# Rescheduling of the projection, transposition and weight-quantisation work across the engines of the attention phase

A Trainium2 kernel in raw Bass, reviewed for correctness before it was run.

## The reference

~~~python
import numpy as np
import jax
import jax.numpy as jnp
def _softmax(x, axis=-1):
    return jax.nn.softmax(x, axis=axis)
def _gelu(x):
    return jax.nn.gelu(x, approximate=True)
def _silu(x):
    return jax.nn.silu(x)
def _sigmoid(x):
    return jax.nn.sigmoid(x)
def _layernorm(x, axis=-1, eps=1e-05):
    m = jnp.mean(x, axis=axis, keepdims=True)
    v = jnp.var(x, axis=axis, keepdims=True)
    return (x - m) / jnp.sqrt(v + eps)
def _scatter_add(tgt, idx, src, axis=0):
    return tgt.at[idx].add(src)
def _segment_sum(src, seg, n):
    return jax.ops.segment_sum(src, seg, n)
kernel_name = 'mk_adaln_ffn_d1_seqx_r4_7fd389'
def setup_inputs(seed: int=0):
    np.random.seed(seed)
    _w = jnp.asarray
    def _rec_inputs():
        import jax
        import jax.numpy as jnp
        _rk = jax.random.key(seed)
        x = 7.22e-05 + 1 * jax.random.normal(jax.random.fold_in(_rk, 1), (16, 256, 512), jnp.float32)
        _lenS = 256 - jax.random.randint(jax.random.fold_in(_rk, 7), (16,), 0, max(1, 256 // 4) + 1, jnp.int32)
        _lenS2 = 256 - jax.random.randint(jax.random.fold_in(_rk, 8), (16,), 0, max(1, 256 // 4) + 1, jnp.int32)
        cond_2048 = jax.random.bernoulli(jax.random.fold_in(_rk, 11), 0.8975, (16, 512)).astype(jnp.float32)
        return (x, cond_2048)
    x, cond_2048 = _rec_inputs()
    def _L0_cond_setup():
        import jax, jax.numpy as jnp
        import numpy as np
        import math
        D_MODEL = 256
        NUM_HEAD = 16
        NEG_INF = -1e+30
        key = jax.random.key(seed)
        k_x, k_m, k_q, k_k, k_v = jax.random.split(key, 5)
        B, C, T = (4, D_MODEL, 512)
        x = jax.random.normal(k_x, (B, C, T), dtype=jnp.float32)
        mask = (jax.random.uniform(k_m, (B, T)) < 0.9).astype(jnp.float32)
        limit = math.sqrt(6.0 / (C + C))
        Wq = jax.random.uniform(k_q, (C, C), minval=-limit, maxval=limit, dtype=jnp.float32)
        Wk = jax.random.uniform(k_k, (C, C), minval=-limit, maxval=limit, dtype=jnp.float32)
        Wv = jax.random.uniform(k_v, (C, C), minval=-limit, maxval=limit, dtype=jnp.float32)
        b = jnp.zeros((1,), dtype=jnp.float32)
        return {'x': x, 'mask': mask, 'Wq': Wq, 'Wk': Wk, 'Wv': Wv, 'b': b}
    _L0_cond_all = _L0_cond_setup()
    _L0_cond_in = {k: v for k, v in _L0_cond_all.items() if k in ('Wq', 'Wk', 'Wv', 'b')}
    del _L0_cond_all
    def _L0_ffn_setup():
        import jax, jax.numpy as jnp
        import numpy as np
        GROUP_SIZE = 64
        def ternary_quant(w_fp32, g=GROUP_SIZE):
            w = w_fp32.astype(jnp.bfloat16)
            w_g = w.reshape(-1, g)
            scale = jnp.clip(jnp.mean(jnp.abs(w_g), axis=-1, keepdims=True), 1e-08, None)
            q = jnp.clip(jnp.round(w_g / scale), -1, 1)
            w_hat = (q * scale).reshape(w.shape)
            return w + jax.lax.stop_gradient(w_hat - w)
        def rms_norm(x):
            eps = jnp.finfo(x.dtype).eps.astype(jnp.float32)
            xf = x.astype(jnp.float32)
            inv = jax.lax.rsqrt(jnp.mean(xf * xf, axis=-1, keepdims=True) + eps)
            return (xf * inv).astype(x.dtype)
        key = jax.random.key(seed)
        k1, k2, k3 = jax.random.split(key, 3)
        B, S, D = (2, 512, 512)
        H = 4 * D
        x = jax.random.normal(k1, (B, S, D), dtype=jnp.float32).astype(jnp.bfloat16)
        w_gate_up = jax.random.normal(k2, (2 * H, D), dtype=jnp.float32) * 0.02
        w_proj = jax.random.normal(k3, (D, H), dtype=jnp.float32) * 0.02
        return {'x': x, 'w_gate_up': w_gate_up, 'w_proj': w_proj}
    _L0_ffn_all = _L0_ffn_setup()
    _L0_ffn_in = {k: v for k, v in _L0_ffn_all.items() if k in ('w_gate_up', 'w_proj')}
    del _L0_ffn_all
    return {'x': x, 'cond_2048': cond_2048, 'L0_cond_Wq': _L0_cond_in['Wq'], 'L0_cond_Wk': _L0_cond_in['Wk'], 'L0_cond_Wv': _L0_cond_in['Wv'], 'L0_cond_b': _L0_cond_in['b'], 'L0_ffn_w_gate_up': _L0_ffn_in['w_gate_up'], 'L0_ffn_w_proj': _L0_ffn_in['w_proj']}
def reference(x, cond_2048, L0_cond_Wq, L0_cond_Wk, L0_cond_Wv, L0_cond_b, L0_ffn_w_gate_up, L0_ffn_w_proj):
    import jax
    import jax.numpy as jnp
    def _L0_cond_ref(x, mask, Wq, Wk, Wv, b):
        import jax, jax.numpy as jnp
        import numpy as np
        import math
        D_MODEL = 256
        NUM_HEAD = 16
        NEG_INF = -1e+30
        B, C, T = x.shape
        H = NUM_HEAD
        Dh = C // H
        def proj(W):
            y = jnp.einsum('oc,bct->bto', W, x)
            return y.reshape(B, T, H, Dh).transpose(0, 2, 1, 3)
        Q, K, V = (proj(Wq), proj(Wk), proj(Wv))
        att = jnp.einsum('bhqd,bhkd->bhqk', Q, K) * (1.0 / math.sqrt(Dh))
        att = att + b[0]
        m = mask[:, None, None, :]
        att = att * m + (1.0 - m) * NEG_INF
        att = jax.nn.softmax(att, axis=-1)
        y = jnp.einsum('bhqk,bhkd->bhqd', att, V)
        y = y.transpose(0, 2, 1, 3).reshape(B, T, C)
        return y.transpose(0, 2, 1)
    def _L0_ffn_ref(x, w_gate_up, w_proj):
        import jax, jax.numpy as jnp
        import numpy as np
        GROUP_SIZE = 64
        def ternary_quant(w_fp32, g=GROUP_SIZE):
            w = w_fp32.astype(jnp.bfloat16)
            w_g = w.reshape(-1, g)
            scale = jnp.clip(jnp.mean(jnp.abs(w_g), axis=-1, keepdims=True), 1e-08, None)
            q = jnp.clip(jnp.round(w_g / scale), -1, 1)
            w_hat = (q * scale).reshape(w.shape)
            return w + jax.lax.stop_gradient(w_hat - w)
        def rms_norm(x):
            eps = jnp.finfo(x.dtype).eps.astype(jnp.float32)
            xf = x.astype(jnp.float32)
            inv = jax.lax.rsqrt(jnp.mean(xf * xf, axis=-1, keepdims=True) + eps)
            return (xf * inv).astype(x.dtype)
        wq_gu = ternary_quant(w_gate_up)
        gu = jnp.einsum('bsd,hd->bsh', x, wq_gu)
        gate, up = jnp.split(gu, 2, axis=-1)
        h = jax.nn.silu(gate) * up
        hn = rms_norm(h)
        wq_p = ternary_quant(w_proj)
        return jnp.einsum('bsh,dh->bsd', hn, wq_p)
    x = x + _L0_ffn_ref(_L0_cond_ref(x, cond_2048, L0_cond_Wq, L0_cond_Wk, L0_cond_Wv, L0_cond_b), L0_ffn_w_gate_up, L0_ffn_w_proj)
    return x
_drawn_inputs = setup_inputs
def setup_inputs(seed=0):
    import zlib
    import numpy as np
    out = dict(_drawn_inputs(seed))
    spreads = {}
    factors = {}
    for name, (base, spread) in spreads.items():
        noise = np.random.default_rng([zlib.crc32(name.encode()), seed]).standard_normal(out[name].shape)
        drawn = base * np.exp(spread * noise) if base else spread * noise
        out[name] = jnp.asarray(drawn.astype(out[name].dtype))
    for name, factor in factors.items():
        out[name] = (out[name] * factor).astype(out[name].dtype)
    return out
~~~

## The kernel before

This version passed the check below.

Parts that the change does not touch are left out, as marked.

~~~python
from contextlib import ExitStack
import concourse.bass as bass
from concourse import mybir
F32 = mybir.dt.float32
F32R = mybir.dt.float32r
BF16 = mybir.dt.bfloat16
ALU = mybir.AluOpType
ACT = mybir.ActivationFunctionType
AX = mybir.AxisListType
P = 128
NB, C, T = 16, 256, 512
NH, DH = 16, 16
GH = 4
NG = NH // GH
CT, TT = C // P, T // P
UNITS = 2 * TT
AV_LAG = 4
FF, D = 2048, 512
FT, KT = FF // P, D // P
QUANT = 64
NEG_INF = -1e30
SCALE = 1.0 / DH ** 0.5
RMS_EPS = 1.1920928955078125e-07
MIN_SCALE = 1.0011717677116394e-08
ROUND_UP = 257.0 / 512.0
Q_PART = (0, 0, 0, 1, 1, 2)
K_PART = (0, 1, 2, 0, 1, 0)
NPROD = len(Q_PART)
ROW_BIAS = NPROD * DH
ROW_MAX = ROW_BIAS + 3
ROWS = ROW_MAX + 3
SHIFT = 2.0 ** 20
CHUNKS = 3
WG = T // QUANT
def wait(eng, sem, value, passed=None):
    if isinstance(value, int) and value <= 0:
        return
    eng.wait_ge(sem, value)
    if passed is not None and not isinstance(value, int):
        eng.sem_inc(passed, 1)
def attention(nc, x, mask, wq, wk, wv, b, w_gate_up, w_proj, parts_d, bias_d, y_d, wgu_d, wp_d):
    with ExitStack() as ctx:
        def sb(name, shape, dt=F32):
            return ctx.enter_context(nc.sbuf_tensor(name, shape, dt))
        def sem(name):
            return ctx.enter_context(nc.semaphore(name))
# ... lines 47 to 81 left out
        sc_ps = [ctx.enter_context(nc.psum_tensor(f"sc_ps{i}", [P, 2, T], F32)) for i in range(2)]
        mx_ps = [ctx.enter_context(nc.psum_tensor(f"mx_ps{i}", [P, T], F32)) for i in range(2)]
        av_ps = ctx.enter_context(nc.psum_tensor("av_ps", [P, T], F32))
        misc = ctx.enter_context(nc.psum_tensor("misc", [P, T], F32))
# ... lines 86 to 102 left out
        parts_out = [sem("parts_out0"), sem("parts_out1")]
        qkx_in = [sem("qkx_in0"), sem("qkx_in1")]
        v_ready = sem("v_ready")
        v_copied = sem("v_copied")
        max_scored = sem("max_scored")
        max_done = sem("max_done")
        max_turned = sem("max_turned")
        max_copied = sem("max_copied")
        max_step = sem("max_step")
        max_split = sem("max_split")
        max_in = sem("max_in")
        scored = sem("scored")
        exp_done = sem("exp_done")
        av_done = sem("av_done")
        av_copied = sem("av_copied")
        y_turned = sem("y_turned")
        y_recip = sem("y_recip")
        y_done = sem("y_done")
        y_out = sem("y_out")
        misc_free = sem("misc_free")
        sp_passed = sem("sp_passed")
        pool_passed = sem("pool_passed")
        wf_in = sem("wf_in")
        w_cast = sem("w_cast")
        w_sum = sem("w_sum")
        w_scale = sem("w_scale")
        w_limit = sem("w_limit")
        w_big = sem("w_big")
        w_step = sem("w_step")
        w_quant = sem("w_quant")
        w_out = sem("w_out")
        CAST_AT = [UNITS + 1, UNITS + 4, UNITS + 5,
                   2 * UNITS + 1, 2 * UNITS + 4, 2 * UNITS + 5, 2 * UNITS + 6, 2 * UNITS + 7, 3 * UNITS]
        SUM_AT = [UNITS + 6, 2 * UNITS + 6, 3 * UNITS + 2]
        def tasks(first, last):
            out = []
            for st in range(NG):
                if not (first and st == 0):
                    out.append((st, 1 if st else 3, "max", st - 1))
                if not last:
                    if st == 0:
                        out += [(st, 1, "qk", 0), (st, 5, "qk", 1), (st, 7, "qk", 2)]
                    if st == 1:
                        out += [(st, 3, "qk", 3)]
                    if st == 3:
                        out += [(st, 5, "v", 0), (st, 7, "v", 1)]
                if not first:
                    if st == 2:
                        out += [(st, 4, "y", 0), (st, 6, "y", 1)]
                    if st == 3:
                        out += [(st, 0, "y", 2), (st, 2, "y", 3)]
            return sorted(out, key=lambda t: (t[0], t[1]))
        def bodies(eng, body):
            body(0, 0, 0, True, False)
            with eng.Fori(0, (NB - 2) // 2) as n:
                body(2 * n + 1, n, 1, False, False)
                body(2 * n + 2, n + 1, 0, False, False)
            body(NB - 1, NB // 2 - 1, 1, False, True)
        block = ctx.enter_context(nc.Block())
        @block.sync
        def _(sp):
            sp.dma_start(xs[:, 0, :, :], x[0].rearrange("(k p) t -> p k t", p=P)).then_inc(x_in[0], 16)
            for i, w in enumerate((wq, wk, wv)):
                sp.dma_start(w_nat[:, i, :, :], w.rearrange("(k p) c -> p k c", p=P)).then_inc(weights_in, 16)
            sp.dma_start(mask_b[:, 0, :], mask[0:1, :].broadcast_to([P, T])).then_inc(mask_in[0], 16)
            sp.dma_start(mask_all[:, :], mask).then_inc(const_in, 16)
            sp.dma_start(b_col[:, :], bass.AP(b.tensor, b.offset, [[0, NB], [1, 1]])).then_inc(const_in, 16)
            def load_x(batch, par):
                sp.dma_start(xs[:, par, :, :], x[batch].rearrange("(k p) t -> p k t", p=P)).then_inc(x_in[par], 16)
                sp.dma_start(mask_b[:, par, :], mask[bass.ds(batch, 1), :].broadcast_to([P, T])).then_inc(mask_in[par], 16)
            def load_w(batch):
                for c in range(2):
                    sp.dma_start(wf[:, c, :], w_gate_up.rearrange("(n c p) d -> n c p d", c=2, p=P)[batch, c]).then_inc(wf_in, 16)
                sp.dma_start(wf[:, 2, :], w_proj.rearrange("(n r) (q d) -> n (r q) d", n=NB, d=T)[batch]).then_inc(wf_in, 16)
            sp.wait_ge(fills, 1)
            for par in range(2):
                for dst, row in ((qx, ROW_BIAS), (kx, ROW_MAX)):
                    sp.dma_start(dst[row:row + 3, par, :, :],
                                 shift_row[:, :].unsqueeze(1).broadcast_to([3, NH, T])).then_inc(shift_in, 16)
            load_x(1, 1)
            def store_parts(batch, par, i):
                tile = 4 * batch + i
                wait(sp, qk_split, tile + 1, sp_passed)
                sp.dma_start(parts_d[par, i // 2, :, P * (i % 2):P * (i % 2) + P, :].rearrange("s c t -> c s t"),
                             parts[:, i % 2, :, :]).then_inc(parts_out[i % 2], 16)
            def load_qkx(batch, par):
                for i in range(2):
                    wait(sp, parts_out[i], 32 * batch + 32, sp_passed)
                for side, (dst, order) in enumerate(((qx, Q_PART), (kx, K_PART))):
                    for g in range(NPROD):
                        sp.dma_start(dst[DH * g:DH * g + DH, par, :, :],
                                     parts_d[par, side, order[g]].rearrange("(h d) t -> d h t", d=DH)).then_inc(qkx_in[par], 16)
                sp.dma_start(kx[ROW_BIAS:ROW_BIAS + 3, par, :, :],
                             bias_d[batch].unsqueeze(1).broadcast_to([3, NH, T])).then_inc(qkx_in[par], 16)
            def load_max(group, par, g):
                wait(sp, max_split, group + 1, sp_passed)
                for i in range(3):
                    sp.dma_start(qx[ROW_MAX + i:ROW_MAX + i + 1, par, GH * g:GH * g + GH, :],
                                 max_p[:, i, :]).then_inc(max_in, 16)
            for i in range(4):
                store_parts(0, 0, i)
            load_w(0)
            sp.wait_ge(bias_step, 5)
            sp.dma_start(bias_d, bias_p[:, :, :]).then_inc(bias_stored, 16)
            sp.wait_ge(bias_stored, 16)
            load_qkx(0, 0)
            def body(batch, uses, par, first, last):
                group = 4 * batch
                if not first:
                    load_max(group - 1, 1 - par, NG - 1)
                if not isinstance(batch, int) or batch + 2 < NB:
                    wait(sp, v_ready, 2 * batch + 2, sp_passed)
                    load_x(batch + 2, par)
                if not last:
                    for i in (0, 1, 2):
                        store_parts(batch + 1, 1 - par, i)
                load_max(group, par, 0)
                if not last:
                    store_parts(batch + 1, 1 - par, 3)
                load_max(group + 1, par, 1)
                if not last:
                    wait(sp, scored, UNITS * group, sp_passed)
                    load_qkx(batch + 1, 1 - par)
                load_max(group + 2, par, 2)
                if not first:
                    wait(sp, y_done, 4 * batch, sp_passed)
                    sp.dma_start(y_d[batch - 1].rearrange("(k p) c -> p k c", p=P), y_s[:, :, :]).then_inc(y_out, 16)
                wait(sp, w_quant, CHUNKS * batch + CHUNKS, sp_passed)
                for c in range(2):
                    sp.dma_start(wgu_d.rearrange("(n c p) d -> n c p d", c=2, p=P)[batch, c], wq2[:, c, :]).then_inc(w_out, 16)
                sp.dma_start(wp_d.rearrange("(n r) (q d) -> n (r q) d", n=NB, d=T)[batch], wq2[:, 2, :]).then_inc(w_out, 16)
                if not last:
                    load_w(batch + 1)
            body(0, 0, 0, True, False)
            with sp.Fori(0, (NB - 4) // 2) as n:
                body(2 * n + 1, n, 1, False, False)
                body(2 * n + 2, n + 1, 0, False, False)
            body(NB - 3, NB // 2 - 2, 1, False, False)
            body(NB - 2, NB // 2 - 1, 0, False, False)
            body(NB - 1, NB // 2 - 1, 1, False, True)
            load_max(4 * NB - 1, 1, NG - 1)
            sp.wait_ge(y_done, 4 * NB)
            sp.dma_start(y_d[NB - 1].rearrange("(k p) c -> p k c", p=P), y_s[:, :, :]).then_inc(y_out, 16)
            sp.wait_ge(y_out, 16 * NB)
            sp.wait_ge(w_out, 16 * CHUNKS * NB)
        @block.gpsimd
        def _(pool):
# ... lines 250 to 253 left out
            def split_qk(batch, i):
# ... lines 255 to 264 left out
                wait(pool, qk_split, tile + 1)
            def split_max(group):
                wait(pool, max_copied, group + 1, pool_passed)
                wait(pool, max_in, 48 * group, pool_passed)
# ... lines 269 to 274 left out
                pool.tensor_tensor(max_p[:, 2, :], max_r[:, 0, :], max_p[:, 1, :], ALU.subtract).then_inc(max_split, 1)
                wait(pool, max_split, group + 1, pool_passed)
            def weights(batch, c):
                n = CHUNKS * batch + c
                wait(pool, w_big, n + 1, pool_passed)
                if c == 0:
                    wait(pool, w_out, 16 * CHUNKS * batch, pool_passed)
                v3 = [t[:, c, :].rearrange("p (g q) -> p g q", q=QUANT) for t in (wq1, wq2)]
                scale = wscale[:, c, :].unsqueeze(2).broadcast_to([P, WG, QUANT])
                pool.tensor_tensor(wq1[:, c, :], wbig[:, c, :], wsign[:, c, :], ALU.mult).then_inc(w_step, 1)
                wait(pool, w_step, 3 * n + 1)
                pool.tensor_tensor(v3[1], v3[0], scale, ALU.mult).then_inc(w_step, 1)
                wait(pool, w_step, 3 * n + 2)
                pool.tensor_tensor(wq1[:, c, :], wq2[:, c, :], wb[:, c, :], ALU.subtract).then_inc(w_step, 1)
                wait(pool, w_step, 3 * n + 3)
                pool.tensor_tensor(wq2[:, c, :], wb[:, c, :], wq1[:, c, :], ALU.add).then_inc(w_quant, 1)
            pool.wait_ge(fills, 2)
            for i in range(4):
                split_qk(0, i)
            def body(batch, uses, par, first, last):
                group = 4 * batch
                if not last:
                    split_qk(batch + 1, 0)
                if not first:
                    split_max(group - 1)
                if not last:
                    split_qk(batch + 1, 1)
                    split_qk(batch + 1, 2)
                split_max(group)
                if not last:
                    split_qk(batch + 1, 3)
                weights(batch, 0)
                split_max(group + 1)
                weights(batch, 1)
                split_max(group + 2)
                weights(batch, 2)
            bodies(pool, body)
            split_max(4 * NB - 1)
        @block.scalar
        def _(act):
            act.wait_ge(wt_ready, 1)
            for i in range(3):
                act.wait_ge(wt_ready, i + 1)
                act.activation(w_t[:, i, :, :], misc[:, :].rearrange("p (k o) -> p k o", k=CT), ACT.Copy).then_inc(misc_free, 1)
            def copy_q(batch, i):
                wait(act, qk_ready, 4 * batch + i + 1)
                wait(act, qk_split, 4 * batch + i - 1)
                act.activation(qk_f[:, i % 2, :], misc[:, :], ACT.Copy).then_inc(qk_copied, 1)
            def lead(batch, i):
                tile = 4 * batch + i
                wait(act, qk_copied, tile + 1)
                wait(act, parts_out[i % 2], 32 * batch + 16 * (i // 2))
                act.activation(parts[:, i % 2, 0, :], qk_f[:, i % 2, :], ACT.Copy).then_inc(lead_done, 1)
            def copy_v(batch, par, i):
                wait(act, v_ready, 2 * batch + i + 1)
                for k in range(2):
                    act.activation(vx[:, par, 2 * i + k, :, 0:DH],
                                   misc[:, C * k:C * k + C].rearrange("p (h d) -> p h d", d=DH), ACT.Copy).then_inc(v_copied, 1)
            for i in range(4):
                if i < 2:
                    copy_q(0, i)
                lead(0, i)
            act.wait_ge(v_fill, 2)
            copy_v(0, 0, 0)
# ... lines 339 to 343 left out
            def exps(group, j):
                unit = UNITS * group + j
                k, half = j // 2, j % 2
                wait(act, scored, unit + 1)
                if half == 0:
                    wait(act, av_done, UNITS * (group - 1) + 2 * k + 2)
                act.activation(probs[:, k, 2 * half:2 * half + 2, :], sc_ps[j % 2][:, :, :], ACT.Exp).then_inc(exp_done, 1)
            def copy_av(group, g):
                wait(act, av_done, UNITS * group + UNITS)
                wait(act, y_turned, TT * (group - g) // NG if isinstance(group, int) else group - g)
                act.activation(av_s[:, g, :], av_ps[:, :], ACT.Copy).then_inc(av_copied, 1)
            def cast_w(batch, c, kind):
                n = CHUNKS * batch + c
                wait(act, wf_in, 16 * CHUNKS * batch + 16 * CHUNKS)
                wait(act, w_quant, n - CHUNKS + 1)
                dst, func = ((wb, ACT.Copy), (wsign, ACT.Sign), (wmag, ACT.Abs))[kind]
                act.activation(dst[:, c, :], wf[:, c, :], func).then_inc(w_cast, 1)
            def step(batch, par, st, do_tasks, exp_group, av_group, pending):
                for j in range(UNITS):
                    if j == AV_LAG - 1 and av_group is not None:
                        copy_av(av_group, (st + 1) % NG)
                    if exp_group is not None:
                        exps(exp_group, j)
                    if pending:
                        kind, b, bpar, i = pending
                        if kind == "max":
                            copy_max(4 * b + i)
                        elif kind == "qk":
                            if i < 2:
                                copy_q(b, i)
                            lead(b, i)
                        elif kind == "v":
                            copy_v(b, bpar, i)
                        pending = None
                    if do_tasks and UNITS * st + j in CAST_AT:
                        n = CAST_AT.index(UNITS * st + j)
                        cast_w(batch, n // 3, n % 3)
                    for (s, at, kind, i) in do_tasks:
                        if (s, at) == (st, j) and kind != "y":
                            pending = (kind, batch, par, i) if kind == "max" else (kind, batch + 1, 1 - par, i)
                return pending
            def body(batch, uses, par, first, last):
                pending = None if first else ("v", batch, par, 1)
                for st in range(NG):
                    s = 4 * batch + st
                    pending = step(batch, par, st, tasks(first, last),
                                   None if first and st < 2 else s - 2, None if first and st < 3 else s - 3, pending)
            bodies(act, body)
            copy_max(4 * NB - 1)
            for st in range(2):
                step(NB, 0, st, [], 4 * NB + st - 2, 4 * NB + st - 3, None)
            copy_av(4 * NB - 1, NG - 1)
        @block.vector
        def _(dve):
            dve.memset(shift_row[:, :], SHIFT).then_inc(fills, 1)
            dve.memset(zero[:, :], 0.0).then_inc(fills, 1)
            dve.memset(vx[:, :, :, :, DH:2 * DH], 0.0).then_inc(v_fill, 1)
            dve.wait_ge(v_fill, 1)
            dve.memset(vx[:, :, :, :, DH:DH + 1], 1.0).then_inc(v_fill, 1)
            dve.wait_ge(const_in, 32)
            m1 = bias_f[:, 0, :]
            dve.tensor_scalar(m1, mask_all[:, :], -1.0, 1.0, ALU.mult, ALU.add).then_inc(bias_made, 1)
            dve.tensor_scalar(bias_f[:, 1, :], mask_all[:, :], b_col[:, 0:1], None, ALU.mult).then_inc(bias_made, 1)
            dve.wait_ge(bias_made, 2)
            dve.scalar_tensor_tensor(out=bias_f[:, 2, :], in0=m1, scalar=NEG_INF, in1=bias_f[:, 1, :],
                                     op0=ALU.mult, op1=ALU.add).then_inc(bias_made, 1)
            dve.wait_ge(bias_made, 3)
            dve.tensor_scalar(bias_f[:, 2, :], bias_f[:, 2, :], 1.0 / SHIFT, None, ALU.mult).then_inc(bias_step, 1)
            dve.wait_ge(bias_step, 1)
            dve.tensor_copy(bias_p[:, 0, :], bias_f[:, 2, :]).then_inc(bias_step, 1)
            dve.wait_ge(bias_step, 2)
            dve.tensor_tensor(bias_f[:, 0, :], bias_f[:, 2, :], bias_p[:, 0, :], ALU.subtract).then_inc(bias_step, 1)
            dve.wait_ge(bias_step, 3)
            dve.tensor_copy(bias_p[:, 1, :], bias_f[:, 0, :]).then_inc(bias_step, 1)
# ... lines 418 to 427 left out
            def max_bank(s, par, i):
                n = GH * TT * s + i
                wait(dve, max_scored, n + 1)
                if i == 0:
                    wait(dve, max_turned, s - 1)
                dve.tensor_reduce(out=neg_max[:, par, i:i + 1], in_=mx_ps[i % 2][:, :], axis=AX.X, op=ALU.max,
                                  negate=True).then_inc(max_done, 1)
            def y_tile(batch, i):
# ... lines 436 to 441 left out
                dve.wait_ge(y_recip, n + 1)
                dve.tensor_tensor(y_s[:, i, :].rearrange("p (h d) -> p h d", d=DH), view[:, :, 0:DH],
                                  rsum[:, i % 2, :].unsqueeze(2).broadcast_to([P, NH, DH]), ALU.mult).then_inc(y_done, 1)
            def sum_w(batch, c):
                wait(dve, w_cast, 3 * (CHUNKS * batch + c) + 3)
                dve.tensor_reduce(out=wabs[:, c, :], in_=wmag[:, c, :].rearrange("p (g q) -> p g q", q=QUANT),
                                  axis=AX.X, op=ALU.add).then_inc(w_sum, 1)
            def scale_w(batch, c):
                wait(dve, w_sum, CHUNKS * batch + c + 1)
                dve.tensor_scalar(wscale[:, c, :], wabs[:, c, :], 1.0 / QUANT, MIN_SCALE, ALU.mult, ALU.max).then_inc(w_scale, 1)
            def limit_w(batch, c):
                wait(dve, w_scale, CHUNKS * batch + c + 1)
                dve.tensor_scalar(wlimit[:, c, :], wscale[:, c, :], ROUND_UP, None, ALU.mult).then_inc(w_limit, 1)
            def compare_w(batch, c):
                wait(dve, w_limit, CHUNKS * batch + c + 1)
                dve.tensor_tensor(wbig[:, c, :].rearrange("p (g q) -> p g q", q=QUANT),
                                  wmag[:, c, :].rearrange("p (g q) -> p g q", q=QUANT),
                                  wlimit[:, c, :].unsqueeze(2).broadcast_to([P, WG, QUANT]), ALU.is_gt).then_inc(w_big, 1)
            def body(batch, uses, par, first, last):
                pending = None
                for st in range(NG):
                    s = 4 * batch + st
                    for j in range(UNITS):
                        max_bank(s, st % 2, 2 * j)
                        if pending:
                            kind, i = pending
                            if kind == "qk":
                                copy_k(batch + 1, uses + par, 1 - par, i)
                            else:
                                y_tile(batch - 1, i)
                            pending = None
                        if UNITS * st + j in SUM_AT:
                            sum_w(batch, SUM_AT.index(UNITS * st + j))
                        for c, at in enumerate(SUM_AT):
                            if UNITS * st + j == at + 1:
                                limit_w(batch, c)
                            if UNITS * st + j == at + 2:
                                compare_w(batch, c)
                        max_bank(s, st % 2, 2 * j + 1)
                        if UNITS * st + j in SUM_AT:
                            scale_w(batch, SUM_AT.index(UNITS * st + j))
                        for (ts, at, kind, i) in tasks(first, last):
                            if (ts, at) == (st, j) and ((kind == "qk" and i >= 2) or kind == "y"):
                                pending = (kind, i)
            bodies(dve, body)
            for i in range(TT):
                y_tile(NB - 1, i)
        @block.tensor
        def _(pe):
            pe.wait_ge(ident_step, 2)
            pe.wait_ge(weights_in, 48)
            for i in range(3):
                if i:
                    pe.wait_ge(misc_free, i)
                for k in range(CT):
                    for o in range(CT):
                        last = pe.transpose(misc[:, C * k + P * o:C * k + P * o + P],
                                            w_nat[:, i, o, P * k:P * k + P], ident[:, :])
                last.then_inc(wt_ready, 1)
            def project_qk(batch, half, par, i):
                wait(pe, x_in[par], 16 * half + 16)
                for k in range(CT):
                    last = pe.matmul(misc[:, :], w_t[:, i // 2, k, P * (i % 2):P * (i % 2) + P], xs[:, par, k, :],
                                     start=(k == 0), stop=(k == CT - 1))
                last.then_inc(qk_ready, 1)
            def project_v(batch, par, i):
                for a in range(2):
                    t0 = P * (2 * i + a)
                    for k in range(CT):
                        last = pe.matmul(misc[:, C * a:C * a + C], xs[:, par, k, t0:t0 + P], w_t[:, 2, k, :],
                                         start=(k == 0), stop=(k == CT - 1))
                last.then_inc(v_ready, 1)
# ... lines 514 to 520 left out
            def after(kind, batch, i):
                if kind == "w":
                    pe.wait_ge(misc_free, i + 1)
                elif kind == "qk":
                    wait(pe, qk_copied, 4 * batch + i + 1)
                elif kind == "v":
                    wait(pe, v_copied, 4 * batch + 2 * i + 2)
                elif kind == "max":
                    wait(pe, max_copied, 4 * batch + i + 1)
                elif kind == "y":
                    wait(pe, y_done, TT * batch + i + 1)
            after("w", 0, 2)
            for i in range(4):
                if i:
                    after("qk", 0, i - 1)
                project_qk(0, 0, 0, i)
            after("qk", 0, 3)
            project_v(0, 0, 0)
            after("v", 0, 0)
            project_v(0, 0, 1)
            def step(batch, half, par, st, do_tasks, previous, exp, av, with_max, first=False):
                s = 4 * batch + st
                if with_max and st == 0:
                    if first:
                        pe.wait_ge(shift_in, 64)
                    wait(pe, qkx_in[par], 16 * (2 * NPROD + 1) * (half + 1))
                def probs_times_v():
                    a = j - AV_LAG
                    lag = 3 if a < 0 else 2
                    if av if a < 0 else exp:
                        values(s - lag, (st - lag) % NG, par if st >= lag else 1 - par, a % UNITS,
                               batch if st >= lag else batch - 1)
                for j in range(UNITS):
                    k, hh = j // 2, j % 2
                    if with_max:
# ... lines 556 to 558 left out
                    if exp:
                        group, g = s - 2, (st + 2) % NG
                        gpar = par if st >= 2 else 1 - par
                        unit = UNITS * group + j
                        if j == 0:
                            wait(pe, max_in, 48 * group + 48)
                        wait(pe, exp_done, unit - 1)
                        for h in range(2):
                            head = GH * g + 2 * hh + h
# ... lines 568 to 572 left out
                    if j != AV_LAG - 1:
                        probs_times_v()
                    for (ts, at, kind, i) in do_tasks:
                        if (ts, at) != (st, j):
                            continue
                        after(*previous)
                        if kind == "max":
                            turn_max(4 * batch + i, (st - 1) % 2)
                            previous = ("max", batch, i)
                        elif kind == "qk":
                            project_qk(batch + 1, half + par, 1 - par, i)
                            previous = ("qk", batch + 1, i)
                        elif kind == "v":
                            project_v(batch + 1, 1 - par, i)
# ... lines 587 to 598 left out
            def values(group, g, par, a, batch):
                k, half = a // 2, a % 2
                wait(pe, exp_done, UNITS * group + 2 * k + 2)
                if a == 0:
                    wait(pe, av_copied, group)
# ... lines 604 to 609 left out
                last.then_inc(av_done, 1)
            def body(batch, uses, par, first, last):
                order = tasks(first, last)
                previous = ("v", batch, 1) if not first else ("v", 0, 1)
                for st in range(NG):
                    previous = step(batch, uses, par, st, order, previous,
                                    not (first and st < 2), not (first and st < 3), True, first)
            bodies(pe, body)
            wait(pe, max_copied, 4 * NB - 1)
            turn_max(4 * NB - 1, 1)
            for st in range(2):
                step(NB, NB // 2, 0, st, [], None, True, True, False)
            for a in range(UNITS - AV_LAG, UNITS):
                values(4 * NB - 1, NG - 1, 1, a, NB - 1)
            wait(pe, max_copied, 4 * NB)
# ... lines 625 to 629 left out
def feed_forward(nc, x, y_d, wgu_d, wp_d, out):
    PAIRS = NB // 2
    N = 2 * C
    with ExitStack() as ctx:
        def sb(name, shape, dt=F32):
            return ctx.enter_context(nc.sbuf_tensor(name, shape, dt))
        def sem(name):
            return ctx.enter_context(nc.semaphore(name))
# ... lines 638 to 656 left out
        with ExitStack() as inner:
            ident_b = inner.enter_context(nc.sbuf_tensor("ident_b", [P, P], BF16))
            gu_n = inner.enter_context(nc.sbuf_tensor("gu_n", [P, 2 * FT, D], BF16))
            p_n = inner.enter_context(nc.sbuf_tensor("p_n", [P, KT, FF], BF16))
            banks = [inner.enter_context(nc.psum_tensor(f"wt_ps{i}", [P, KT, P], BF16)) for i in range(4)]
            idb = inner.enter_context(nc.semaphore("idb"))
            w_in = [inner.enter_context(nc.semaphore(f"w_in{i}")) for i in range(5)]
            turned = inner.enter_context(nc.semaphore("turned"))
            copied = [inner.enter_context(nc.semaphore(f"wcopied{i}")) for i in range(2)]
            block = inner.enter_context(nc.Block())
            TILES = 3 * FT
            Q = 2 * FT // 4
# ... lines 669 to 684 left out
            def _(pe):
                pe.wait_ge(idb, 2)
                for t in range(TILES):
# ... lines 688 to 693 left out
                    for k in range(KT):
                        src = gu_n[:, t, P * k:P * k + P] if t < 2 * FT else p_n[:, k, P * (t - 2 * FT):P * (t - 2 * FT) + P]
                        last = pe.transpose(banks[t % 4][:, k, :], src, ident_b[:, :])
                    last.then_inc(turned, 1)
# ... lines 698 to 725 left out
        gate_ps = [ctx.enter_context(nc.psum_tensor(f"gate_ps{i}", [P, N], F32)) for i in range(2)]
        up_ps = [ctx.enter_context(nc.psum_tensor(f"up_ps{i}", [P, N], F32)) for i in range(2)]
        out_ps = [ctx.enter_context(nc.psum_tensor(f"out_ps{i}", [P, D], F32)) for i in range(4)]
# ... lines 729 to 767 left out
        def _(pool):
# ... lines 769 to 771 left out
            def add_squares(n, par, more):
                for f in range(FT):
                    wait(pool, sq_done, FT * n + f + 1, pool_passed)
                    if f == 0:
                        wait(pool, ssq_summed, n - 1, pool_passed)
                        pool.tensor_copy(ssq[:, par, :], sq[:, f % 2, :]).then_inc(ssq_done, 1)
                    else:
                        wait(pool, ssq_done, FT * n + f)
                        pool.tensor_tensor(ssq[:, par, :], ssq[:, par, :], sq[:, f % 2, :], ALU.add).then_inc(ssq_done, 1)
# ... lines 781 to 786 left out
            def inverse(n):
                wait(pool, inv_step, n + 1, pool_passed)
                wait(pool, res_done, 4 * n + 4)
                pool.tensor_tensor(inv[:, 1, :], inv[:, 0, :], power[:, :], ALU.pow).then_inc(inv_done, 1)
            def body(n, par, first=False, last=False):
                between = add_squares(n, par, not last)
                next(between)
                if not first:
                    inverse(n - 1)
                for _ in between:
                    pass
            body(0, 0, first=True)
            with pool.Fori(0, (PAIRS - 2) // 2) as n:
                body(2 * n + 1, 1)
# ... lines 801 to 804 left out
        def _(act):
# ... lines 806 to 815 left out
            def lead(n, f):
# ... lines 817 to 821 left out
                act.activation(sq[:, f % 2, :], h[:, f % 2, :], ACT.Square).then_inc(sq_done, 1)
            def body(n, par, first=False, last=False):
                for f in range(FT):
                    tile(n, f)
                    lead(n, f)
                    if not last and 4 <= f < 4 + KT:
                        if f == 4:
                            wait(act, up_ready, FT * n)
                        lead_y(act, n + 1, 1 - par, f - 4)
                    if f == 0 and not first:
                        copy_raw(n - 1)
            body(0, 0, True)
# ... lines 834 to 839 left out
        def _(dve):
# ... lines 841 to 853 left out
            def finish(n, i):
# ... lines 855 to 859 left out
                dve.scalar_tensor_tensor(out=res[:, i, :], in0=raw[:, i, :], scalar=inv[:, 1, i:i + 1], in1=xt[:, i, :],
                                         op0=ALU.mult, op1=ALU.add).then_inc(res_done, 1)
            def body(n, par, first=False):
                for f in range(FT):
                    tile(n, f)
                    if not first:
                        if f == 1:
                            inverse(n - 1, 1 - par)
# ... lines 868 to 879 left out
        def _(pe):
# ... lines 881 to 887 left out
            def project(n, f):
# ... lines 889 to 898 left out
                last.then_inc(proj_used, 1)
            def body(n, par, first=False):
                wait(pe, y_split, KT * n + KT)
                for f in range(FT):
# ... lines 903 to 910 left out
                    if f == 0:
                        if not first:
                            project(n - 1, FT - 1)
                    else:
                        if f == 1 and not first:
                            sum_squares(n - 1, 1 - par)
                        project(n, f - 1)
# ... lines 918 to 924 left out
def adaln_ffn(nc, x, mask, wq, wk, wv, b, w_gate_up, w_proj, out):
    parts_d = nc.dram_tensor("parts_d", [2, 2, 3, C, T], BF16, kind="Internal").ap()
    bias_d = nc.dram_tensor("bias_d", [NB, 3, T], BF16, kind="Internal").ap()
    y_d = nc.dram_tensor("y_d", [NB, T, C], F32, kind="Internal").ap()
    wgu_d = nc.dram_tensor("wgu_d", [2 * FF, D], BF16, kind="Internal").ap()
    wp_d = nc.dram_tensor("wp_d", [D, FF], BF16, kind="Internal").ap()
    attention(nc, x, mask, wq, wk, wv, b, w_gate_up, w_proj, parts_d, bias_d, y_d, wgu_d, wp_d)
    feed_forward(nc, x, y_d, wgu_d, wp_d, out)
_INS = ["x", "cond_2048", "L0_cond_Wq", "L0_cond_Wk", "L0_cond_Wv", "L0_cond_b", "L0_ffn_w_gate_up", "L0_ffn_w_proj"]
_OUTS = [((16, 256, 512), "float32")]
def kernel(**inputs):
# ... lines 936 to 941 left out
    for name in _INS:
        a = _np.ascontiguousarray(inputs[name])
        arrays[f"in_{name}_dram"] = a
        args.append(nc.dram_tensor(f"in_{name}_dram", a.shape, _mybir.dt.from_np(a.dtype), kind="ExternalInput").ap())
    for i, (shape, dtype) in enumerate(_OUTS):
        dt = _mybir.dt.from_np(_np.dtype(dtype))
        args.append(nc.dram_tensor(f"out_{i}_dram", shape, dt, kind="ExternalOutput").ap())
# ... lines 949 to 953 left out
~~~

## The change

The change spreads the side work of the attention pipeline more evenly over the 32 units of each batch. Weight casts start in step 0, each chunk's compare is placed further behind its sum, scale and limit, and the q/k and v projections get wider gaps. Sync stores the first projected tile earlier, and Pool splits the second row-max group ahead of the first weight chunk. The arithmetic, buffers and semaphores stay the same.

~~~diff
--- before.py
+++ after.py
@@ -130,26 +130,28 @@
         w_big = sem("w_big")
         w_step = sem("w_step")
         w_quant = sem("w_quant")
         w_out = sem("w_out")
-        CAST_AT = [UNITS + 1, UNITS + 4, UNITS + 5,
-                   2 * UNITS + 1, 2 * UNITS + 4, 2 * UNITS + 5, 2 * UNITS + 6, 2 * UNITS + 7, 3 * UNITS]
-        SUM_AT = [UNITS + 6, 2 * UNITS + 6, 3 * UNITS + 2]
+        CAST_AT = [5, 7, 8, 9, 11, 12, 16, 18, 20]
+        SUM_AT = [9, 13, 21]
+        COMPARE_AT = [13, 21, 29]
         def tasks(first, last):
             out = []
             for st in range(NG):
                 if not (first and st == 0):
-                    out.append((st, 1 if st else 3, "max", st - 1))
+                    out.append((st, 1 if st > 1 else 3, "max", st - 1))
                 if not last:
                     if st == 0:
-                        out += [(st, 1, "qk", 0), (st, 5, "qk", 1), (st, 7, "qk", 2)]
+                        out += [(st, 1, "qk", 0), (st, 5, "qk", 1)]
                     if st == 1:
-                        out += [(st, 3, "qk", 3)]
+                        out += [(st, 1, "qk", 2), (st, 5, "qk", 3)]
+                    if st == 2:
+                        out += [(st, 5, "v", 0)]
                     if st == 3:
-                        out += [(st, 5, "v", 0), (st, 7, "v", 1)]
+                        out += [(st, 5, "v", 1)]
                 if not first:
                     if st == 2:
-                        out += [(st, 4, "y", 0), (st, 6, "y", 1)]
+                        out += [(st, 4, "y", 0), (st, 7, "y", 1)]
                     if st == 3:
                         out += [(st, 0, "y", 2), (st, 2, "y", 3)]
             return sorted(out, key=lambda t: (t[0], t[1]))
         def bodies(eng, body):
@@ -207,15 +209,17 @@
             sp.wait_ge(bias_stored, 16)
             load_qkx(0, 0)
             def body(batch, uses, par, first, last):
                 group = 4 * batch
+                if not last:
+                    store_parts(batch + 1, 1 - par, 0)
                 if not first:
                     load_max(group - 1, 1 - par, NG - 1)
                 if not isinstance(batch, int) or batch + 2 < NB:
                     wait(sp, v_ready, 2 * batch + 2, sp_passed)
                     load_x(batch + 2, par)
                 if not last:
-                    for i in (0, 1, 2):
+                    for i in (1, 2):
                         store_parts(batch + 1, 1 - par, i)
                 load_max(group, par, 0)
                 if not last:
                     store_parts(batch + 1, 1 - par, 3)
@@ -302,10 +306,10 @@
                     split_qk(batch + 1, 2)
                 split_max(group)
                 if not last:
                     split_qk(batch + 1, 3)
+                split_max(group + 1)
                 weights(batch, 0)
-                split_max(group + 1)
                 weights(batch, 1)
                 split_max(group + 2)
                 weights(batch, 2)
             bodies(pool, body)
@@ -382,9 +386,9 @@
                         if (s, at) == (st, j) and kind != "y":
                             pending = (kind, batch, par, i) if kind == "max" else (kind, batch + 1, 1 - par, i)
                 return pending
             def body(batch, uses, par, first, last):
-                pending = None if first else ("v", batch, par, 1)
+                pending = None
                 for st in range(NG):
                     s = 4 * batch + st
                     pending = step(batch, par, st, tasks(first, last),
                                    None if first and st < 2 else s - 2, None if first and st < 3 else s - 3, pending)
@@ -469,18 +473,18 @@
                                 copy_k(batch + 1, uses + par, 1 - par, i)
                             else:
                                 y_tile(batch - 1, i)
                             pending = None
-                        if UNITS * st + j in SUM_AT:
-                            sum_w(batch, SUM_AT.index(UNITS * st + j))
-                        for c, at in enumerate(SUM_AT):
-                            if UNITS * st + j == at + 1:
-                                limit_w(batch, c)
-                            if UNITS * st + j == at + 2:
-                                compare_w(batch, c)
+                        unit = UNITS * st + j
+                        if unit - 1 in SUM_AT:
+                            scale_w(batch, SUM_AT.index(unit - 1))
                         max_bank(s, st % 2, 2 * j + 1)
-                        if UNITS * st + j in SUM_AT:
-                            scale_w(batch, SUM_AT.index(UNITS * st + j))
+                        if unit - 1 in SUM_AT:
+                            limit_w(batch, SUM_AT.index(unit - 1))
+                        if unit in COMPARE_AT:
+                            compare_w(batch, COMPARE_AT.index(unit))
+                        if unit in SUM_AT:
+                            sum_w(batch, SUM_AT.index(unit))
                         for (ts, at, kind, i) in tasks(first, last):
                             if (ts, at) == (st, j) and ((kind == "qk" and i >= 2) or kind == "y"):
                                 pending = (kind, i)
             bodies(dve, body)
~~~

## The check

The check is the build for the chip, then a run in the instruction-level simulator with its race detector on. The run must end, and the outputs must be finite and agree with the reference within bounds. The ways it can end:

A. it passes
B. a data race: two accesses to the same memory (SBUF, PSUM or DRAM) that nothing orders, a PSUM bank conflict among them
C. a semaphore race: a wait that different increments can meet, or an increment or clear that is not ordered with a wait and can change what the wait sees
D. deadlock or hang: instructions wait on each other for ever, whether the build finds the cycle, the simulator stops, or the run times out
E. NaN or inf turns up in an output or on the way
F. wrong values: finite, but they differ from the reference by more than the check allows
G. a read of memory that was never written or still holds another tile's data, or an access out of bounds
H. the build refuses the kernel: no space, an operand or instruction that the hardware rules do not allow, or a check of the builder such as low-precision accumulation
I. the chip stops the program with an error

## The review, before the run

Notation: batch b, unit (st, j), with `UNITS = 8`.

**vx reuse (the place of least trust).** `project_v(b+1, 0)` moves from (3,5) to (2,5), so `copy_v` writes `vx[1-par]` at ACT (2,6).
- That half holds V of batch b-1, whose last reader is group 4b-1.
- `lag = 3 if a < 0 else 2` puts that group's last values unit at st 2, j=3. From j=4 on, PE reads `par`.
- ACT has by then run `copy_av(4b-1, 3)` at (2,3), which waits `av_done >= 8(4b-1)+8 = 32b`. The write is ordered after every read, with two units to spare.

**misc bank.** The PE order is qk0 (0,1), max (0,3), qk1 (0,5), qk2 (1,1), max (1,3), qk3 (1,5), max (2,1), y0 (2,4), v0 (2,5), y1 (2,7), y2 (3,0), max (3,1), y3 (3,2), v1 (3,5).
- No two tasks share a unit, and each runs `after(*previous)`.
- v0 at (2,5) needs `y_done` from DVE (2,5). DVE runs `y_tile` there after max bank 10, which PE issues before its tasks.
- y1 at (2,7) needs `v_copied >= 4(b+1)+2`, from ACT (2,6).
- y2 at (3,0) needs y1 from DVE (3,0), behind max bank 0, whose `max_turned` wait was met at (2,1).

**Pending slots.** ACT tasks are never on adjacent units, and v1 is now consumed at (3,6). `pending = None` at body start is therefore right, and PE's reset to `("v", batch, 1)` still names the last task. For batch 0, the earlier version already started with None, so the second V copy must be in the omitted prologue lines. DVE's y1 carries from (2,7) to (3,0) inside one body.

**Sync order.** `store_parts(b+1, ·, 0)` now precedes `load_max(4b-1)`.
- It waits for `split_qk(b+1, 0)`, Pool's first operation in the body, fed by ACT (0,2).
- PE needs `load_max(4b-1)` only at (1,0), so there is no cycle.
- `lead(b+1, 2)` at (1,2) needs that store complete, which the move helps.
- `parts_d[1-par]` was last read by `load_qkx(b-1)`. PE waited on its `qkx_in` in body b-1, before the projection that leads to this `qk_split`.

**Pool order.** ACT supplies qk0, max(4b-1), qk1, qk2, max(4b), qk3, max(4b+1), max(4b+2). Pool consumes them in the same order. Weight chunks 0 and 1 wait for compares at units 13 and 21, both before the copy of max(4b+2) at unit 26.

**Weight chain.**
- Casts for chunks 0, 1 and 2 end at ACT units 8, 12 and 20. Sums are at 9, 13 and 21, waiting `w_cast` 9b+3, 9b+6 and 9b+9.
- Scale and limit follow at 10, 14 and 22; compares at 13, 21 and 29. Each wait is already produced earlier in DVE order.
- The first cast of batch b, at unit 5, needs `wf_in >= 48b+48`. That load follows `w_quant >= 3b`, which needs DVE unit 29 of batch b-1 and nothing from ACT in batch b beyond unit 5. It can stall but not deadlock.

**Weight buffers.** All are indexed by chunk. Reuse in the next batch passes through the cast's wait `w_quant >= n - CHUNKS + 1` and then `w_cast`. That covers `wscale`, `wbig`, `wlimit`, `wmag` and `wb`. `wf` is reloaded only after all three chunks are quantised.

**Other buffers.**
- `qk_f`: both copies still wait for the split two tiles back.
- `neg_max`: `max_turned >= s-1` still holds with the turn at (1,3).
- `xs` and `mask_b`: reloaded after `v_ready >= 2b+2`, with qk3's copy waited for at (2,1).
- `av_s`: the copy at (3,3) waits for y3, turned at (3,2).

**Shared DMA counters.** `load_max(4b)` cannot start before PE (1,3), after PE's wait for the previous group at (1,0). Groups 4b+1 and 4b+2 are analogous. The two `parts_out[0]` stores of a batch cannot overlap, because the second depends on `lead`, which waits for the first.

**Edges.** Batch 0 skips the first max, and its casts use the prologue's `load_w(0)`. The last batch drops the q/k and v tasks, and the tail's misc order is as before.

**Numerics, shapes and space** are unchanged. The omitted bodies of `split_qk`, `turn_max` and `copy_k` are the residual risk.

Chances: A 90%, B 3%, C 1%, D 3%, E 0.5%, F 1%, G 0.5%, H 0.5%, I 0.5%.

Forecast: A.

## The result

The version passed the check.

## An earlier try

An earlier version of this change failed with a data race:

~~~text
RaceCondition: Single-core race (core 0)
WRITE(vx) without proper synchronization with prior op WRITE(vx) which is Activation instruction #50, but this WRITE is only synchronized with Activation instructions through #49.
Prior Instruction I-1357 : ACT Activation wait:S[v_ready]>=4 out=[dt.float32@vx_set+3072:[[4096, 128], [32, 16], [1, 16]]] in=[dt.float32@misc_set:[[512, 128], [1, 256]], 0, 1, 0] func=ActivationFunctionType.Copy  update:S[v_copied]++1
Current Instruction I-1392 : ACT Activation wait:S[v_ready]>=R[Activation_tmp_1389] out=[dt.float32@vx_set+3072:[[4096, 128], [32, 16], [1, 16]]] in=[dt.float32@misc_set:[[512, 128], [1, 256]], 0, 1, 0] func=ActivationFunctionType.Copy  update:S[v_copied]++1
~~~

From that version to this one:

~~~diff
--- before.py
+++ after.py
@@ -381,19 +381,19 @@
                         pending = None
                     if do_tasks and UNITS * st + j in CAST_AT:
                         n = CAST_AT.index(UNITS * st + j)
                         cast_w(batch, n // 3, n % 3)
                     for (s, at, kind, i) in do_tasks:
                         if (s, at) == (st, j) and kind != "y":
                             pending = (kind, batch, par, i) if kind == "max" else (kind, batch + 1, 1 - par, i)
                 return pending
             def body(batch, uses, par, first, last):
-                pending = None if first else ("v", batch, par, 1)
+                pending = None
                 for st in range(NG):
                     s = 4 * batch + st
                     pending = step(batch, par, st, tasks(first, last),
                                    None if first and st < 2 else s - 2, None if first and st < 3 else s - 3, pending)
             bodies(act, body)
             copy_max(4 * NB - 1)
             for st in range(2):
                 step(NB, 0, st, [], 4 * NB + st - 2, 4 * NB + st - 3, None)
             copy_av(4 * NB - 1, NG - 1)
~~~

## Which parts matter

Each of these was run through the same check:

- the change without its part at lines 141 to 151 (from `out.append((st, 1 if st else 3, "max", st - 1))`) of the kernel before: deadlocked ("DeadlockException: Deadlock detected! / simulate(): machine quiescent with 6 timeline(s) still parked — deadlock: /   core 0 I-1392: parked on SemWait { wait: SyncWait { sync_type: semaphore, id: 132, ant_name: Some("scored"), wait_mode: sem_ge_reg, wait_value: None, wait_reg: Some("Activation_tmp_1388") }, receive_overhead_ns: 4 }")
- the change without its part at lines 211 to 211 (from `if not first:`) of the kernel before: deadlocked ("DeadlockException: Deadlock detected! / simulate(): machine quiescent with 11 timeline(s) still parked — deadlock: /   core 0 I-101: parked on SemWait { wait: SyncWait { sync_type: semaphore, id: 118, ant_name: Some("qk_split"), wait_mode: sem_ge_imm, wait_value: Some(7), wait_reg: None }, receive_overhead_ns: 0 }")

## Why

**What the pass rests on.** The new task table and the state of the ACT `pending` slot at a body's start must change together. Two runs bracket this.

In the kernel before, V copy 1 is projected at (3, 7), stays pending past the body's end, and is seeded back by `pending = None if first else ("v", batch, par, 1)`. The new table has `out += [(st, 5, "v", 1)]` in step 3. ACT now makes that copy at (3, 6), and no later ACT task of the body fills the slot, so `pending = None` is right.

- **Table new, seed kept (earlier try).** The copy ran at (3, 6) of batch 0 and again at the start of batch 1. Both printed instructions write `vx_set+3072`. The first waits `S[v_ready]>=4`, which is 2·1+1+1 for batch 1, i=1. The second comes from the loop and waits only for `v_ready`. That count was already reached, so nothing orders it behind the first write. The race detector refused it. The seed line is the whole difference from this version.
- **Seed removed, table old (part left out).** V copy 1 of batch 1 never runs. In code order, ACT passes (0, 0) of batch 1 with an empty slot and goes on to `exps`. PE reaches `after(*previous)` at (0, 1) and needs `v_copied` at 4·1+2·1+2 = 8. The prologue gives 4 and V copy 0 gives 2, so the count stays at 6. PE waits for a copy that ACT has passed, and ACT waits for `scored` from PE's later units. The printed wait on `scored` with a register fits; PE's own wait is not printed.

**The q/k stores.** `store_parts(batch + 1, 1 - par, 0)` moved to the head of the Sync body, and the later loop became `for i in (1, 2)`. With the first half left out, store 0 of batch 1 is missing.
- ACT's `lead(1, 2)` waits `parts_out[0]` at 32·1+16 = 48, while the prologue's two stores give 32.
- Sync, later in its body, waits `qk_split` at 7 (tile 6) before store 2, the next increment of `parts_out[0]`.
- The body of `split_qk` is left out; with Pool making that split only after `lead`, as the hang suggests, the circle closes. The printed `Some(7)` is Sync's wait.

This shows that the store is needed. It does not show that it must come before `load_max`; that order alone was not run.

**V buffer.** `copy_v` for V 0 now writes `vx[1-par]` at (2, 6). The last reads of batch b-1's V belong to group 4b-1 and end at (2, 3). `copy_av` at ACT (2, 3) waits `av_done` 32b, so the write follows them. A `copy_v` that ran before that `copy_av`, with its projection ahead of those last reads on PE, would lose this order (not run).

**misc bank.** No two tasks share a unit, and each passes `after(*previous)`. Several tasks stand on adjacent units; the pair of y tiles that does so is y1 at (2, 7) and y2 at (3, 0). DVE takes y1 at (3, 0) after max bank 0, and `max_turned` for that bank was met at (2, 1).

**Weights.** The casts of the chunks end at units 8, 12 and 20; sums follow at 9, 13 and 21, scale and limit at 10, 14 and 22, compares at 13, 21 and 29. `w_cast`, `w_sum`, `w_scale`, `w_limit` and `w_big` each rise in chunk order. A sum placed ahead of its casts could stall DVE (not run).

**Not settled.** No run isolates the new Pool order, the weight tables or the early V projection. These rest on reading and on the pass as a whole. Several helper bodies are left out.

## On a chip

A pass shows an order that held in the simulator's run; it does not show whether the new spacing is faster on a chip. The Trainium skill's DMA page says a DMA's semaphore can climb in pieces before all data has landed, so a chip run also leans on no two stores sharing a `parts_out` slot being in flight together; the code gives that if the left-out body of `split_qk` waits for `lead`, because `lead` waits for the earlier store and the next store waits for the split; nothing shown says whether the simulator models the partial counts.

## The review in hindsight

The forecast was right. The deciding step was "v1 is now consumed at (3,6). `pending = None` at body start is therefore right", together with the remark that PE's reset to `("v", batch, 1)` still names the last task. The earlier try and the run with the old table confirm both directions: a kept seed copies V twice, and an empty start with the old table copies it never.

The ranking could have been sharper. The review named "vx reuse" as the place of least trust and closed it with reads against the new write. The failure that had occurred on `vx` was a second write of the same tile from the slot, which the review settled in one line further down. Multiplying out `v_copied` for one batch (4 per batch, 2 from each V task) would have backed that line with a count.

On Sync order, "which the move helps" is about speed; the run with the part left out shows only that a missing store deadlocks.

## What to carry to other kernels

When a task moves within a software-pipelined body, check what state crosses the body's edge: a slot seeded at the start must match what the previous body left unfinished. Count how often each handed-over operation runs per batch; twice gave a write race here, never gave a deadlock. When an operation is taken out of a loop and placed earlier, check that both halves of the move are there, because a missing producer leaves a cumulative counter short: a later wait on it can starve, as here, or be met by a different increment than the one meant. Being on the same engine did not order two writes of one tile for this check; look for a semaphore order between them.
